# A change to a kernel

A Trainium2 kernel in raw Bass. Each change is traced through the code before it is run; then its result is given, and at the end why.

## The inputs

From the reference program:

~~~python
kernel_name = 'mk_gps_d1_gnn_r32_1caf4e'
~~~

The reference program's inputs, by name, type and shape:

~~~text
x: float32 [3125, 256]
src: int32 [50000]
dst: int32 [50000]
edge_attr_128: float32 [50000, 128]
L0_gnn_W_edge: float32 [128, 256]
L0_gnn_b_edge: float32 [256]
L0_gnn_W1: float32 [256, 256]
L0_gnn_b1: float32 [256]
L0_gnn_W2: float32 [256, 256]
L0_gnn_b2: float32 [256]
L0_gnn_eps: float32 []
L0_gnn_gamma: float32 [256]
L0_gnn_beta: float32 [256]
L0_mix_Wq: float32 [256, 256]
L0_mix_Wkv: float32 [512, 256]
L0_mix_Wproj: float32 [256, 256]
L0_mix_bproj: float32 [256]
L0_ffn_Wr: float32 [256, 8]
L0_ffn_br: float32 [8]
L0_ffn_ln_g: float32 [8, 256]
L0_ffn_ln_b: float32 [8, 256]
L0_ffn_W1: float32 [8, 256, 1024]
L0_ffn_b1: float32 [8, 1024]
L0_ffn_W2: float32 [8, 1024, 256]
L0_ffn_b2: float32 [8, 256]
~~~

## The kernel

This version passes the check below. Parts that the changes do not touch are left out, as marked.

~~~python
import concourse.bass as bass
from concourse import mybir
from contextlib import ExitStack
F32 = mybir.dt.float32
F32R = mybir.dt.float32r
I32 = mybir.dt.int32
ALU = mybir.AluOpType
ACT = mybir.ActivationFunctionType
AX = mybir.AxisListType
PE = mybir.EngineType.PE
DVE = mybir.EngineType.DVE
ACT_ENGINE = mybir.EngineType.Activation
POOL = mybir.EngineType.Pool
P = 128
NODES, DIM = 3125, 256
# ... lines 16 to 19 left out
TILE = 125
TILES = NODES // TILE
CHUNK_TILES = 5
CHUNKS = TILES // CHUNK_TILES
GT = 6
GROUP = GT * P
GROUPS = -(-EDGES // GROUP)
TAIL = EDGES - (GROUPS - 1) * GROUP
PAIRS = GT // 2
PIECES = 4
DEN0 = 2 * TILES + 1
# ... lines 31 to 35 left out
NODES_PAD = COLS * COL_CHUNKS
# ... lines 37 to 48 left out
CONST_DMAS = 10
# ... lines 50 to 65 left out
def build(nc, a, out):
    with ExitStack() as ctx:
# ... lines 68 to 78 left out
        qT = sb("qT", [P, HALVES, NODES_PAD])
# ... lines 80 to 94 left out
        ea = view(work, 0, 2, GT, EDGE_DIM)
        xg_work = view(work, 1536, 2, GT, DIM)
        xg = [xg_work[:, 0], xg_work[:, 1]]
        msg = view(work, 4608, 2, GT, DIM)
        onehot = view(work, 7680, 2, GT, P)
# ... lines 100 to 136 left out
        relT = sb("relT", [P, GROUPS, GT])
        srcT = sb("srcT", [P, GROUPS, GT], I32)
        idx_cur = sb("idx_cur", [P, GT], I32)
# ... lines 140 to 143 left out
        eaT = sb("eaT", [P, 2, GT, P])
# ... lines 145 to 168 left out
        iota_f = sb("iota_f", [P, P])
# ... lines 170 to 172 left out
        below = sb("below", [P, P])
        ones = sb("ones", [P, P])
        blocks = sb("blocks", [P, P])
        st = sb("st", [P, TILES, 6])
        ln = sb("ln", [P, 8, TILES])
        ek = sb("ek", [P, DIM])
        k_t = sb("k_t", [P, DIM])
        v_t = sb("v_t", [P, HALVES, P + 2])
        eq = sb("eq", [P, HALVES, TILE])
        rq = sb("rq", [P, HALVES, TILE])
        rk = sb("rk", [P, DIM])
        ctxT = sb("ctxT", [P, HALVES, P])
        ctx_m = sb("ctx_m", [P, HALVES, P])
        ksum_m = sb("ksum_m", [P, HALVES, P])
        attn_w = sb("attn_w", [P, HALVES, DIM])
        bn = sb("bn", [P, HALVES, COL_CHUNKS, 6])
        mv = sb("mv", [P, HALVES, 2])
        bns = sb("bns", [P, 4, HALVES])
        logits = sb("logits", [P, TILES, EXPERTS])
        rs = sb("rs", [P, 10, TILES])
        rsi = sb("rsi", [P, 4, TILES], I32)
        ex = sb("ex", [P, 6, EXPERTS])
        exi = sb("exi", [P, EXPERTS], I32)
        tokid = sb("tokid", [P, TILES])
        tokid_i = sb("tokid_i", [P, TILES], I32)
        slot_f = sb("slot_f", [P, 3, LIST])
        tok_i = sb("tok_i", [P, LIST], I32)
        row_i = sb("row_i", [P, LIST], I32)
        ej = sb("ej", [P, 2, SLOTS])
        ej_i = sb("ej_i", [1, SLOTS + 8], I32)
        first_i = sb("first_i", [1, EXPERTS], I32)
        more_i = sb("more_i", [1, 1], I32)
        tokc = sb("tokc", [P, TOKS], I32)
        rowc = sb("rowc", [P, 2], I32)
        banks = ctx.enter_context(nc.psum_tensor("banks", [P, 8 * 512], F32))
# ... lines 208 to 213 stand in the diff
        xT_ps = sem("xT_ps")
        xT_copied = sem("xT_copied")
        wc_sum = sem("wc_sum")
        wc_ready = sem("wc_ready")
        xw_done = sem("xw_done")
        xw_copied = sem("xw_copied")
        xw_T = sem("xw_T")
        xw_scaled = sem("xw_scaled")
        top_ready = sem("top_ready")
        top_T = sem("top_T")
        miss_known = sem("miss_known")
        small_in = sem("small_in")
        ids_in = sem("ids_in")
        pool_chain = sem("pool_chain")
        pool_passed = sem("pool_passed")
        consts_made = sem("consts_made")
        dve_chain = sem("dve_chain")
        var_ready = sem("var_ready")
        sd_ready = sem("sd_ready")
        ln_ready = sem("ln_ready")
        xn_ready = sem("xn_ready")
        rows_ready = sem("rows_ready")
        rows_stored = [sem(f"rows_stored{i}") for i in range(STAGES)]
        ids_memset = sem("ids_memset")
        rel_ready = sem("rel_ready")
        ids_T = sem("ids_T")
        tables_ready = sem("tables_ready")
        wT_ready = sem("wT_ready")
        wT_copied = sem("wT_copied")
        ea_in = [sem(f"ea_in{u}") for u in range(2)]
        idx_ready = sem("idx_ready")
        h_zero = sem("h_zero")
        xg_in = [[sem(f"xg_in{u}_{q}") for q in range(PAIRS)] for u in range(NB)]
        eaT_ps = sem("eaT_ps")
        eaT_ready = sem("eaT_ready")
        e_ready = sem("e_ready")
        sums_done = sem("sums_done")
        msg_ready = sem("msg_ready")
        onehot_ready = sem("onehot_ready")
# ... lines 253 to 258 left out
        mx_kv_out = sem("mx_kv_out")
        mx_k = sem("mx_k")
        mx_q = sem("mx_q")
        mx_q_out = sem("mx_q_out")
        mx_qT = sem("mx_qT")
        mx_ctx = sem("mx_ctx")
# ... lines 265 to 340 left out
        def by_half(b):
            return b[:, 0:HALVES * P].rearrange("p (h c) -> p h c", h=HALVES)[:, :, 0:TILE]
# ... lines 343 to 348 left out
        def load_edges(sp, g, n, u, fresh):
            if not fresh:
                sp.wait_ge(eaT_ps, n - 1)
            rows = a["edge_attr_128"][bass.ds(g * GROUP, GROUP), :].rearrange("(p j) d -> p (j d)", j=GT)
            sp.dma_start(ea[:, u].rearrange("p j d -> p (j d)"), rows).then_inc(ea_in[u], 16)
        def load_tail(sp, n, u):
            sp.wait_ge(eaT_ps, n - 1)
            sp.dma_start(ea[0:TAIL, u, 0], a["edge_attr_128"][(GROUPS - 1) * GROUP:EDGES, :]).then_inc(ea_in[u], 16)
        def transpose_edges(pe, n, r, u, fresh=False, tiles=GT):
# ... lines 358 to 377 left out
        def aggregate_tail(pe, n, u):
            pe.wait_ge(agg_copied, n)
            pe.wait_ge(agg_read, n)
            pe.wait_ge(onehot_ready, n + 1)
            pe.wait_ge(msg_ready, PAIRS * (n + 1))
            nc.tensor.matmul(bank[5][:, 0:DIM], onehot[:, u, 0], msg[:, u, 0], start=True, stop=True).then_inc(agg_ready, 1)
        def aggregate(pe, n, u, fresh=False):
            if not fresh:
                pe.wait_ge(agg_copied, n)
                pe.wait_ge(agg_read, n)
            pe.wait_ge(onehot_ready, n + 1)
            for j in range(GT):
                if j % 2 == 0:
                    pe.wait_ge(msg_ready, PAIRS * n + j // 2 + 1)
                last = nc.tensor.matmul(bank[5][:, 0:DIM], onehot[:, u, j], msg[:, u, j], start=(j == 0), stop=(j == GT - 1))
            last.then_inc(agg_ready, 1)
        def turn_window(pe, n):
            pe.wait_ge(agg_copied, n + 1)
            pe.wait_ge(agg_read, n)
            for h in range(HALVES):
                last = nc.tensor.transpose(bank[5][:, DIM + h * P:DIM + (h + 1) * P], agg[:, h * P:(h + 1) * P], ident[:])
            last.then_inc(agg_T, 1)
        def copy_window(act, n):
            act.wait_ge(agg_ready, n + 1)
            act.wait_ge(agg_T, n)
            nc.scalar.copy(agg, bank[5][:, 0:DIM]).then_inc(agg_copied, 1)
        def copy_edges(act, n, u, fresh, alone=0):
            act.wait_ge(eaT_ps, n + 1)
            if not fresh:
                act.wait_ge(e_ready, PAIRS * (n - 1 + alone))
            nc.scalar.copy(eaT[:, u].rearrange("p (b k) c -> p b (k c)", b=2), eaT_out).then_inc(eaT_ready, 1)
        def copy_tail(act, n, u):
            act.wait_ge(eaT_ps, n + 1)
            act.wait_ge(e_ready, PAIRS * (n - 1))
            nc.scalar.copy(eaT[:, u, 0], eaT_out[:, 0, 0:P]).then_inc(eaT_ready, 1)
        def relu_tail(act, n, u):
            act.wait_ge(sums_done, PAIRS * (n + 1))
            nc.scalar.activation(msg[:, u, 0], msg[:, u, 0], ACT.Relu).then_inc(msg_ready, PAIRS)
        def relu_messages(act, n, u):
            for q in range(PAIRS):
                act.wait_ge(sums_done, PAIRS * n + q + 1)
                nc.scalar.activation(msg[:, u, 2 * q:2 * q + 2], msg[:, u, 2 * q:2 * q + 2], ACT.Relu
                                     ).then_inc(msg_ready, 1)
        def mark_window(dve, g, u):
# ... lines 422 to 427 stand in the diff
        def add_tail(dve, n, r, b, u):
            dve.wait_ge(e_ready, PAIRS * (n + 1))
            dve.wait_ge(xg_in[b][0], 32 * r + 16)
            nc.vector.tensor_tensor(msg[:, u, 0], bank[2][:, 0:DIM], xg[b][:, 0], ALU.add).then_inc(sums_done, PAIRS)
        def add_nodes(dve, n, r, b, u):
            for q in range(PAIRS):
                dve.wait_ge(e_ready, PAIRS * n + q + 1)
                dve.wait_ge(xg_in[b][q], 32 * (r + 1))
                nc.vector.tensor_tensor(msg[:, u, 2 * q:2 * q + 2],
                                        bank[2 + q][:].rearrange("p (k c) -> p k c", k=2),
                                        xg[b][:, 2 * q:2 * q + 2], ALU.add).then_inc(sums_done, 1)
        def add_window(dve, n, start, mixed, fresh=False):
            dve.wait_ge(agg_T, n + 1)
            if not fresh:
                dve.wait_ge(agg_read, n)
            dve.wait_ge(mx_h, mixed)
            w = hT[:, :, bass.ds(start, WINDOW)]
            nc.vector.tensor_tensor(w, bank[5][:, DIM:2 * DIM].rearrange("p (h c) -> p h c", h=HALVES),
                                    w, ALU.add).then_inc(agg_read, 1)
        def mixed_by(n):
            return min(TILES, n // 2 + 1)
        def rounds_of(b):
            return len(range(b, GROUPS, NB))
        def raw_piece(i):
            e, q = i // W_PIECES, i % W_PIECES
            first = HALVES * HIDDEN // W_PIECE
            if q < first:
                k, c = q * W_PIECE // HIDDEN, q * W_PIECE % HIDDEN
                return a["L0_ffn_W1"][e][k * P:(k + 1) * P, c:c + W_PIECE], raw[i % RAWS]
            rows = W_PIECE // DIM * P
            return (a["L0_ffn_W2"][e][(q - first) * rows:(q - first + 1) * rows, :].rearrange("(c p) d -> p c d", p=P),
                    raw[i % RAWS].rearrange("p (c d) -> p c d", d=DIM))
        def load_raw(sp, i):
            if i >= RAWS:
                sp.wait_ge(raw_low, i - RAWS + 1)
            d, s = raw_piece(i)
# ... lines 464 to 486 left out
        def _(sp):
# ... lines 488 to 492 left out
            for name, t in (("dst", dst_i), ("src", src_i)):
# ... lines 494 to 496 left out
                sp.dma_start(t[GROUPS - 1:GROUPS, 0:TAIL], v[full:EDGES].unsqueeze(0)).then_inc(ids_in, 16)
# ... lines 498 to 519 left out
            assert len(loads) == CONST_DMAS
# ... lines 521 to 526 left out
            for n in range(2, GROUPS - 1):
                load_edges(sp, n, n, n % 2, False)
                with nc.allow_non_contiguous_dma(reason="small columns of constants"):
                    for s, d in loads[2 * (n - 2):2 * (n - 1)]:
                        sp.dma_start(s, d).then_inc(consts_in, 16)
# ... lines 532 to 600 left out
        def _(pool):
# ... lines 602 to 621 left out
            nc.gpsimd.memset(qT[:, :, NODES:NODES_PAD], 0.0).then_inc(consts_made, 1)
# ... lines 623 to 627 left out
            for n in range(GROUPS):
                rows, tiles = (P, GT) if n < GROUPS - 1 else (TAIL, 1)
# ... lines 630 to 637 left out
            with pool.If(again > 0):
                with pool.Fori(0, WINDOWS) as w:
                    with pool.Fori(0, GROUPS) as g:
# ... lines 641 to 648 left out
                        for j in range(GT):
# ... lines 650 to 654 left out
            for c in range(1, CHUNKS):
                pool.wait_ge(y_relu, 2 * c + 2)
                nc.gpsimd.tensor_tensor(y_cur[c], y_cur[c], qT[:, :, c * CHUNK_TILES * TILE:(c + 1) * CHUNK_TILES * TILE],
# ... lines 658 to 703 left out
        def _(pe):
# ... lines 705 to 714 left out
            def x_route(c):
# ... lines 716 to 719 left out
                for j, (a0, n) in enumerate(((0, SPLIT), (SPLIT, CHUNK_TILES - SPLIT))):
                    first = XROWS - EXPERTS - (j * CHUNKS + c) * EXPERTS
                    for h in range(HALVES):
                        last = nc.tensor.matmul(bank[7][0:XROWS, 0:n * TILE], wc_rows[:, h, first:first + XROWS],
                                                qT[:, h, lo + a0 * TILE:lo + (a0 + n) * TILE], start=(c == 0 and j == 0 and h == 0),
                                                stop=(c == CHUNKS - 1), skip_group_check=True)
                last.then_inc(xw_done, 1)
            pe.wait_ge(small_in, 32)
            for k in range(HALVES):
                last = nc.tensor.matmul(bank[3][:, 0:EXPERTS], ones[:], wr[:, k], start=(k == 0), stop=(k == 1))
            last.then_inc(wc_sum, 1)
            pe.wait_ge(rel_ready, 1)
            nc.tensor.transpose(bank[6][0:1, 0:GROUPS], gstat[:, 0:1], ident[0:GROUPS, 0:GROUPS])
            for j in range(GT):
                nc.tensor.transpose(bank[4][:, j * GROUPS:(j + 1) * GROUPS], rel[:, j:GROUP:GT], ident[0:GROUPS, 0:GROUPS])
            nc.tensor.transpose(bank[4][:, GT * GROUPS:(GT + 1) * GROUPS], rel[:, 0:P], ident[0:GROUPS, 0:GROUPS])
            for j in range(GT):
                nc.tensor.transpose(bank[5][:, j * GROUPS:(j + 1) * GROUPS], src_f[:, j:GROUP:GT], ident[0:GROUPS, 0:GROUPS])
            nc.tensor.transpose(bank[5][:, GT * GROUPS:(GT + 1) * GROUPS], src_f[:, 0:P], ident[0:GROUPS, 0:GROUPS]).then_inc(ids_T, 1)
            x_transpose(0)
            x_route(0)
            x_transpose(1)
            x_transpose(2)
            x_route(1)
            pe.wait_ge(weights_in, WEIGHT_DMAS * 16)
            pe.wait_ge(tables_ready, 5)
            for rb in range(8):
                for k in range(HALVES):
                    if rb < 2:
                        o = bank[3][:, k * 256 + rb * P:k * 256 + (rb + 1) * P]
                    elif rb < 6:
                        o = bank[4 + k][:, (rb - 2) * P:(rb - 1) * P]
                    else:
                        o = bank[6][:, k * 256 + (rb - 6) * P:k * 256 + (rb - 5) * P]
                    last = nc.tensor.transpose(o, w_natural[:, rb, k * P:(k + 1) * P], ident[:])
            last.then_inc(wT_ready, 1)
            x_transpose(3)
            x_route(2)
            x_transpose(4)
            x_route(3)
# ... lines 760 to 773 stand in the diff
                                                qT[:, k, t * TILE:(t + 1) * TILE], start=(k == 0), stop=(k == 1))
                last.then_inc(mx_q, 1)
            def mix_context(t):
                pe.wait_ge(mx_k, t + 1)
                if t == 0:
                    pe.wait_ge(xw_copied, 1)
                for h in range(HALVES):
                    last = nc.tensor.matmul(bank[7][:, h * (P + 2):h * (P + 2) + P + 1], k_t[0:TILE, h * P:(h + 1) * P],
                                            v_t[0:TILE, h, 0:P + 1], start=(t == 0 and h == 0), stop=(t == TILES - 1),
                                            skip_group_check=True)
# ... lines 784 to 790 stand in the diff
            def attn_weights():
                pe.wait_ge(attn_w_copied, 1)
                for h in range(HALVES):
                    last = nc.tensor.matmul(bank[7][:, h * DIM:(h + 1) * DIM], ctxT[:, h], wpT[:, h], start=True, stop=True)
                last.then_inc(attn_w_ps, 1)
            def attn_den(c):
                if c == 0:
                    pe.wait_ge(attn_w_copied, 2)
                    pe.wait_ge(mx_qT, TILES)
                if c >= 1:
                    pe.wait_ge(den_out, 2 * c)
                if c >= 2:
                    pe.wait_ge(ao_ready, 2 * c - 2)
                for h in range(HALVES):
                    last = nc.tensor.matmul(bank[6 + h][:, 0:COLS], ksum_m[:, h], qT[:, h, c * COLS:(c + 1) * COLS],
                                            start=True, stop=True)
                last.then_inc(den_ps, 1)
            def attn_out(c):
                pe.wait_ge(qn_ready, c + 1)
                pe.wait_ge(den_out, 2 * min(c + 2, COL_CHUNKS))
                if c >= 1:
                    pe.wait_ge(ao_ready, 2 * c)
                for o in range(HALVES):
                    for h in range(HALVES):
                        last = nc.tensor.matmul(bank[6 + o][:, 0:COLS], attn_w[:, h, o * P:(o + 1) * P], qn[:, h],
                                                start=(h == 0), stop=(h == 1))
                    last.then_inc(ao_ps, 1)
            pe.wait_ge(xT_copied, 3 * CHUNKS)
            transpose_group(0)
            x_route(4)
            pe.wait_ge(wT_copied, 4)
            for n in range(GROUPS):
                if n >= 2:
                    turn_window(pe, n - 2)
                if n + 1 < GROUPS:
                    transpose_group(n + 1)
                if n < GROUPS - 1:
                    embed_edges(pe, n, n % 2, n == 0)
                else:
                    embed_tail(pe, n, n % 2)
# ... lines 831 to 838 stand in the diff
                    if n % 2 == 0:
                        mix_kv(n // 2)
                    else:
# ... lines 842 to 848 stand in the diff
                    attn_out((n - DEN0 - 3) // 2)
            turn_window(pe, GROUPS - 2)
            aggregate_tail(pe, GROUPS - 1, (GROUPS - 1) % 2)
            turn_window(pe, GROUPS - 1)
            again = pe.value_load(miss_i[0:1, 0:1], min_val=0, max_val=1)
            with pe.If(again > 0):
                pe.wait_ge(pass_tables, 3)
                for j in range(GT):
                    nc.tensor.transpose(bank[4][:, j * GROUPS:(j + 1) * GROUPS], rel[:, j:GROUP:GT], ident[0:GROUPS, 0:GROUPS])
                nc.tensor.transpose(bank[4][:, GT * GROUPS:(GT + 1) * GROUPS], rel[:, 0:P], ident[0:GROUPS, 0:GROUPS]).then_inc(pass_T, 1)
                pe.wait_ge(pass_done, 1)
                with pe.Fori(0, WINDOWS) as w:
                    with pe.Fori(0, GROUPS) as g:
                        n = (w + 1) * GROUPS + g
                        transpose_edges(pe, n, n - GROUPS + GROUPS // 2, 0).then_inc(eaT_ps, 1)
                        embed_edges(pe, n, 0)
                        aggregate(pe, n, 0)
                        turn_window(pe, n)
            with pe.Else():
                pe.nop()
            pe.wait_ge(edges_done, 1)
            def mlp1_first():
                for o in range(HALVES):
                    for k in range(HALVES):
                        last = nc.tensor.matmul(bank[o][:, 0:COLS], w1[:, k, o * P:(o + 1) * P], hT[:, k, 0:COLS],
                                                start=(k == 0), stop=(k == 1))
                    last.then_inc(z1_ps, 1)
            def mlp1(c, u):
                pe.wait_ge(w12_low, 2)
                pe.wait_ge(h_low, c)
                for o in range(HALVES):
                    pe.wait_ge(z1_ready, 2 * (c - 1) + o + 1)
                    for k in range(HALVES):
                        for m, (w, h) in enumerate(((w1_hi, h_hi), (w1_lo, h_hi), (w1_hi, h_lo))):
                            last = nc.tensor.matmul(bank[o][:, 0:COLS], w[:, k, o * P:(o + 1) * P], h[:, u, k],
                                                    start=(k == 0 and m == 0), stop=(k == 1 and m == 2))
# ... lines 885 to 907 left out
            def y_turn(q):
# ... lines 909 to 911 left out
                elif b == 0:
# ... lines 913 to 933 left out
            zeros = eq[:].rearrange("p h c -> p (h c)")
# ... lines 935 to 1025 left out
        def _(act):
# ... lines 1027 to 1030 left out
                for d, s in node_rows(a["x"], xs[:, c * CHUNK_TILES:(c + 1) * CHUNK_TILES], c):
                    act.dma_start(s, d).then_inc(x_in[c], 16)
            act.wait_ge(consts_made, 12)
            def normalise_x(r, chunks):
                lo, hi = chunks[0] * CHUNK_TILES, (chunks[-1] + 1) * CHUNK_TILES
                act.wait_ge(var_ready, r + 1)
                nc.scalar.activation(ln[0:TILE, 3, lo:hi], ln[0:TILE, 2, lo:hi], ACT.Sqrt).then_inc(sd_ready, 1)
                act.wait_ge(ln_ready, r + 1)
                for t in range(lo, hi):
                    nc.scalar.activation(xs[0:TILE, t], xs[0:TILE, t], ACT.Identity, bias=ln[0:TILE, 5, t:t + 1],
                                         scale=ln[0:TILE, 4, t:t + 1]).then_inc(xn_ready, 1)
            def copy_xT(c):
                act.wait_ge(xT_ps, c + 1)
                for b, m in enumerate((2, 2, 1)):
                    t = c * CHUNK_TILES + 2 * b
                    nc.scalar.copy(qT[:, :, t * TILE:(t + m) * TILE].rearrange("p h (m c) -> p h m c", m=m),
                                   bank[b][:, 0:m * HALVES * TILE].rearrange("p (m h c) -> p h m c", m=m, h=HALVES)
                                   ).then_inc(xT_copied, 1)
            normalise_x(0, LEAD[0])
            copy_xT(0)
            normalise_x(1, LEAD[1])
            copy_xT(1)
            normalise_x(2, LEAD[2])
            copy_xT(2)
            act.wait_ge(wT_ready, 1)
            nc.scalar.copy(wqT[:], bank[3][:].rearrange("p (k c) -> p k c", k=2)).then_inc(wT_copied, 1)
            for k in range(2):
                nc.scalar.copy(wkvT[:, k], bank[4 + k][:]).then_inc(wT_copied, 1)
            nc.scalar.copy(wpT[:], bank[6][:].rearrange("p (k c) -> p k c", k=2)).then_inc(wT_copied, 1)
            for c in range(3, CHUNKS):
                copy_xT(c)
            act.wait_ge(xn_ready, TILES)
            nc.scalar.preload_act_table(ACT.Exp)
            def mix_kv(t):
                act.wait_ge(mx_kv, t + 1)
                if t >= 1:
# ... lines 1067 to 1073 stand in the diff
                act.wait_ge(mx_q, t + 1)
# ... lines 1075 to 1081 stand in the diff
                               ).then_inc(attn_w_copied, 1)
            def copy_attn_w():
                act.wait_ge(attn_w_ps, 2)
                nc.scalar.copy(attn_w[:], bank[7][:].rearrange("p (h c) -> p h c", h=2)).then_inc(attn_w_copied, 1)
            def attn_den(c):
                act.wait_ge(den_ps, c + 1)
                if c >= 2:
                    act.wait_ge(qn_ready, c - 1)
                for h in range(HALVES):
                    nc.scalar.activation(dinv[:, c % 2, h], bank[6 + h][:, 0:COLS],
                                         ACT.Identity, bias=tiny[:]).then_inc(den_out, 1)
            def attn_bias(c):
                for o in range(HALVES):
                    act.wait_ge(ao_ps, 2 * c + o + 1)
                    nc.scalar.activation(qT[:, o, c * COLS:(c + 1) * COLS], bank[6 + o][:, 0:COLS], ACT.Identity,
                                         bias=cvec[:, BPROJ, o:o + 1]).then_inc(ao_ready, 1)
            def copy_group(n):
                if n < GROUPS - 1:
                    copy_edges(act, n, n % 2, n < 2)
                else:
                    copy_tail(act, n, n % 2)
            copy_group(0)
            act.wait_ge(xw_done, CHUNKS)
            nc.scalar.copy(xw[:], bank[7][0:XROWS, 0:SPLIT * TILE]).then_inc(xw_copied, 1)
            for n in range(GROUPS):
                if n + 1 < GROUPS:
                    copy_group(n + 1)
                if 1 <= n <= 2 * TILES:
                    if n % 2 == 1:
# ... lines 1111 to 1119 stand in the diff
                    attn_den((n - DEN0 - 1) // 2)
                if n >= DEN0 + 4 and (n - DEN0 - 4) % 2 == 0:
                    attn_bias((n - DEN0 - 4) // 2)
                if n >= 1:
                    copy_window(act, n - 1)
                if n < GROUPS - 1:
# ... lines 1126 to 1131 stand in the diff
                    act.wait_ge(weights_in, WEIGHT_DMAS * 16)
                    nc.scalar.copy(w1_hi[:], w1[:]).then_inc(w12_high, 1)
                if n == 6:
                    nc.scalar.copy(w2_hi[:], w2[:]).then_inc(w12_high, 1)
            copy_window(act, GROUPS - 1)
            again = act.value_load(miss_i[0:1, 0:1], min_val=0, max_val=1)
            with act.If(again > 0):
                with act.Fori(0, WINDOWS) as w:
                    with act.Fori(0, GROUPS) as g:
                        n = (w + 1) * GROUPS + g
                        copy_edges(act, n, 0, False, 1)
                        relu_messages(act, n, 0)
                        copy_window(act, n)
            with act.Else():
                act.nop()
            def high_h(c, u):
                if c == 1:
                    act.wait_ge(edges_done, 1)
                if c >= 3:
                    act.wait_ge(z1_ps, 2 * (c - 2) + 2)
                nc.scalar.copy(h_hi[:, u], hT[:, :, c * COLS:(c + 1) * COLS]).then_inc(h_high, 1)
            def mlp1(c, u):
                for o in range(HALVES):
                    act.wait_ge(z1_ps, 2 * c + o + 1)
                    if c >= 2:
                        act.wait_ge(z_low, 2 * (c - 2) + o + 1)
                    nc.scalar.activation(z1[:, u, o], bank[o][:, 0:COLS], ACT.Relu, bias=cvec[:, B1, o:o + 1]
                                         ).then_inc(z1_ready, 1)
            def mlp2(c):
                for o in range(HALVES):
                    act.wait_ge(z2_ps, 2 * c + o + 1)
                    nc.scalar.activation(hT[:, o, c * COLS:(c + 1) * COLS], bank[2 + o][:, 0:COLS], ACT.Identity,
                                         bias=cvec[:, B2, o:o + 1]).then_inc(z2_ready, 1)
            high_h(1, 1)
            mlp1(0, 0)
            for c in range(1, COL_CHUNKS):
# ... lines 1168 to 1177 left out
            for c in range(CHUNKS):
                for o in range(HALVES):
                    nc.scalar.activation(y_cur[c][:, o], hT[:, o, c * CHUNK_TILES * TILE:(c + 1) * CHUNK_TILES * TILE],
                                         ACT.Relu, bias=bns[:, 3, o:o + 1], scale=bns[:, 2, o:o + 1]).then_inc(y_relu, 1)
# ... lines 1182 to 1259 left out
        def _(dve):
# ... lines 1261 to 1286 left out
            def add_bias(c):
# ... lines 1288 to 1290 left out
                nc.vector.tensor_tensor(table_stage[0:TILE, c % STAGES], xs[0:TILE, c * CHUNK_TILES:(c + 1) * CHUNK_TILES],
                                        b_edge[0:TILE].unsqueeze(1).to_broadcast([TILE, CHUNK_TILES, DIM]), ALU.add
# ... lines 1293 to 1296 left out
            nc.vector.scalar_tensor_tensor(out=wc, in0=bank[3][:, 0:EXPERTS].unsqueeze(1).to_broadcast([P, HALVES, EXPERTS]),
# ... lines 1298 to 1310 left out
            step(nc.vector.tensor_copy(iota_f[:], iota_i[:]))
            dve.wait_ge(ids_T, 1)
            tail = slice((GT + 1) * GROUPS - 1, (GT + 1) * GROUPS)
            nc.vector.tensor_copy(srcT[:], bank[5][:, 0:GT * GROUPS].rearrange("p (j g) -> p g j", j=GT)
                                  ).then_inc(tables_ready, 1)
            nc.vector.tensor_copy(relT[:], bank[4][:, 0:GT * GROUPS].rearrange("p (j g) -> p g j", j=GT)
                                  ).then_inc(tables_ready, 1)
            nc.vector.tensor_copy(base_row[:, 0:GROUPS], bank[6][0:1, 0:GROUPS]).then_inc(tables_ready, 1)
            dve.wait_ge(tables_ready, 3)
            nc.vector.tensor_copy(srcT[:, GROUPS - 1, 0:1], bank[5][:, tail]).then_inc(tables_ready, 1)
            nc.vector.tensor_copy(relT[:, GROUPS - 1, 0:1], bank[4][:, tail]).then_inc(tables_ready, 1)
            norm_of_x(2, LEAD[2])
            for c in range(1, CHUNKS - 1):
                add_bias(c)
            add_bias(CHUNKS - 1)
            dve.wait_ge(weights_in, WEIGHT_DMAS * 16)
            step(nc.vector.tensor_scalar(eps1[:], eps1[:], 1.0, None, ALU.add))
            step(nc.vector.tensor_copy(part_f[:], part_i[:]))
            step(nc.vector.tensor_copy(tokid[:], tokid_i[:]))
            step(nc.vector.scalar_tensor_tensor(out=span, in0=dst_f, scalar=float(FAR), in1=rel,
                                                op0=ALU.is_lt, op1=ALU.mult))
            nc.vector.tensor_reduce(gstat[:, 1:2], span, AX.X, ALU.max).then_inc(top_ready, 1)
            dve.wait_ge(top_T, 1)
            step(nc.vector.tensor_reduce(gstat[0:1, 3:4], bank[6][0:1, 0:GROUPS], AX.X, ALU.max))
            nc.vector.tensor_scalar(miss_i[:], gstat[0:1, 3:4], float(WINDOW), None, ALU.is_ge).then_inc(miss_known, 1)
            dve.wait_ge(miss_known, 1)
            def mix_h(t):
                if t >= 2:
                    dve.wait_ge(agg_read, 2 * t - 3)
                w = hT[:, :, t * TILE:(t + 1) * TILE]
                nc.vector.scalar_tensor_tensor(out=w, in0=qT[:, :, t * TILE:(t + 1) * TILE], scalar=eps1[:], in1=w,
                                               op0=ALU.mult, op1=ALU.add).then_inc(mx_h, 1)
            def h_group(n):
                if n % 2 == 0 and n < 2 * TILES:
                    if n // 2 % CHUNK_TILES == 0:
                        dve.wait_ge(xT_copied, 3 * (n // 2 // CHUNK_TILES + 1))
                    mix_h(n // 2)
            def mix_k(t):
# ... lines 1349 to 1359 stand in the diff
                for h in range(HALVES):
                    c = bank[7][:, h * (P + 2):h * (P + 2) + P + 1]
                    nc.vector.tensor_tensor(ctx_m[:, h], c[:, 0:P], blocks[:], ALU.mult).then_inc(ctx_masked, 1)
                    nc.vector.tensor_scalar(ksum_m[:, h], blocks[:], c[:, P:P + 1], None, ALU.mult
                                            ).then_inc(ctx_masked, 1)
            def attn_inverse(c, k):
                n = COLS // 2
                d = dinv[:, c % 2, k // 2, k % 2 * n:(k % 2 + 1) * n]
                dve.wait_ge(den_out, 2 * c + 2)
                nc.vector.reciprocal(d, d).then_inc(den_inv, 1)
            def attn_norm(c):
                dve.wait_ge(den_inv, PIECES * (c + 1))
                if c >= 1:
                    dve.wait_ge(ao_ps, 2 * c)
                nc.vector.scalar_tensor_tensor(out=qn, in0=dinv[:, c % 2], scalar=1e6,
                                               in1=qT[:, :, c * COLS:(c + 1) * COLS],
                                               op0=ALU.min, op1=ALU.mult).then_inc(qn_ready, 1)
            def windows_from(g):
                return nc.values_load_multi_w_load_instructions(base_row[0:1, g:g + GT], engines=(DVE,), min_val=0,
                                                                max_val=NODES - 1)[1]
            dve.wait_ge(h_zero, 1)
            h_group(0)
            for n in range(GROUPS):
                if n + 1 < GROUPS:
                    h_group(n + 1)
                last = n == GROUPS - 1
                if n >= 2:
                    add_window(dve, n - 2, starts[(n - 2) % GT], mixed_by(n + 1), n == 2)
                if n >= 2:
# ... lines 1389 to 1398 stand in the diff
                if last:
# ... lines 1400 to 1405 stand in the diff
                    round_low(dve, n - 3)
                if n == 5:
                    dve.wait_ge(w12_high, 1)
                    nc.vector.tensor_tensor(w1_lo[:], w1[:], w1_hi[:].bitcast(F32), ALU.subtract).then_inc(w12_low, 1)
# ... lines 1410 to 1419 stand in the diff
                        attn_norm(c)
            for n in range(GROUPS - 2, GROUPS):
                add_window(dve, n, starts[n % GT], TILES)
            round_low(dve, SPLITS - 1)
            again = dve.value_load(miss_i[0:1, 0:1], min_val=0, max_val=1)
            with dve.If(again > 0):
                nc.vector.tensor_scalar(rel, rel, float(WINDOW), None, ALU.is_ge).then_inc(pass_tables, 1)
                dve.wait_ge(pass_tables, 1)
                nc.vector.scalar_tensor_tensor(out=rel, in0=dst_f, scalar=float(4 * FAR), in1=rel,
                                               op0=ALU.add, op1=ALU.mult).then_inc(pass_tables, 1)
                dve.wait_ge(pass_tables, 2)
                nc.vector.tensor_scalar(rel, rel, float(4 * FAR), None, ALU.subtract).then_inc(pass_tables, 1)
                dve.wait_ge(pass_tables, 3)
                dve.wait_ge(pass_T, 1)
                nc.vector.tensor_copy(relT[:, 0:GROUPS - 1],
                                      bank[4][:, 0:GT * GROUPS].rearrange("p (j g) -> p g j", j=GT)[:, 0:GROUPS - 1]
                                      ).then_inc(pass_tables, 1)
                nc.vector.memset(relT[:, GROUPS - 1], -4.0 * FAR).then_inc(pass_tables, 1)
                dve.wait_ge(pass_tables, 5)
                nc.vector.tensor_copy(relT[:, GROUPS - 1, 0:1], bank[4][:, (GT + 1) * GROUPS - 1:(GT + 1) * GROUPS]
                                      ).then_inc(pass_done, 1)
                with dve.Fori(0, WINDOWS) as w:
                    dve.wait_ge(pass_done, w + 1)
                    dve.sem_inc(pass_begun, 1)
                    with dve.Fori(0, GROUPS) as g:
                        n = (w + 1) * GROUPS + g
                        mark_window(dve, g, 0)
                        add_nodes(dve, n, n - GROUPS + rounds_of(0), 0, 0)
                        add_window(dve, n, w * WINDOW, TILES)
                    nc.vector.tensor_scalar(relT[:], relT[:], float(WINDOW), None, ALU.subtract).then_inc(pass_done, 1)
                dve.wait_ge(agg_read, (WINDOWS + 1) * GROUPS)
            with dve.Else():
                dve.nop()
            dve.wait_ge(agg_read, GROUPS)
            nc.vector.memset(eq[:], 0.0).then_inc(edges_done, 1)
            def low_h(c, u):
# ... lines 1456 to 1496 left out
            dve.wait_ge(consts_in, CONST_DMAS * 16)
            step(nc.vector.tensor_scalar(part_f[:], part_f[:], float(NODES), None, ALU.add))
            step(nc.vector.tensor_scalar(tokid[:], tokid[:], 1.0, None, ALU.add))
            step(nc.vector.tensor_scalar(ex[:, 0], iota_f[:, 0:EXPERTS], -1.0, float(EXPERTS), ALU.mult, ALU.add))
# ... lines 1501 to 1504 left out
            for j, (lo, n) in enumerate(((0, SPLIT), (SPLIT, CHUNK_TILES - SPLIT))):
                part = bank[7][0:TILE, 0:n * XROWS].rearrange("p (k j c e) -> p j c k e", k=n, j=2, c=CHUNKS)[:, j]
                nc.vector.tensor_tensor(lg[:, :, lo:lo + n], part,
                                        sd0[:, :, lo:lo + n].unsqueeze(3).to_broadcast([TILE, CHUNKS, n, EXPERTS]), ALU.mult
# ... lines 1509 to 1511 left out
            nc.vector.tensor_tensor(y_cur[0], y_cur[0], qT[:, :, 0:CHUNK_TILES * TILE], ALU.add).then_inc(y_first, 1)
# ... lines 1513 to 1534 left out
            by_t = lambda v: v.unsqueeze(2).to_broadcast([TILE, TILES, EXPERTS])
            by_e = lambda v: v.unsqueeze(1).to_broadcast([TILE, TILES, EXPERTS])
# ... lines 1537 to 1547 left out
            for s, src in ((0, lg), (1, R[:, 3])):
# ... lines 1549 to 1554 left out
                step(nc.vector.tensor_tensor(R[:, 4], src, by_t(S[:, s]), ALU.is_equal))
                step(nc.vector.tensor_tensor(R[:, 4], R[:, 4], by_e(ex[0:TILE, 0]), ALU.mult))
                step(nc.vector.tensor_reduce(S[:, 6], R[:, 4], AX.X, ALU.max))
                step(nc.vector.tensor_tensor(R[:, s], R[:, 4], by_t(S[:, 6]), ALU.is_equal))
# ... lines 1559 to 1581 left out
            step(nc.vector.tensor_tensor(R[:, 3:5], R[:, 0:2], R[:, 5].unsqueeze(1).to_broadcast([TILE, 2, TILES, EXPERTS]),
# ... lines 1583 to 1589 left out
            def mark_slots(c, u, fresh):
# ... lines 1591 to 1594 left out
                for s in range(2):
                    narrow = [TILE, CHUNK_TILES, LIST]
                    nc.vector.tensor_tensor(oh[0:TILE, u, s], iota_f[0:TILE, 0:LIST].unsqueeze(1).to_broadcast(narrow),
                                            S[:, s, ts_].unsqueeze(2).to_broadcast(narrow), ALU.is_equal
                                            ).then_inc(oh_made, 1)
                for s in range(2):
                    dve.wait_ge(oh_made, 2 * c + s + 1)
                    nc.vector.tensor_tensor(oa[0:TILE, u, s * CHUNK_TILES:(s + 1) * CHUNK_TILES, 0:LIST], oh[0:TILE, u, s],
                                            tokid[0:TILE, ts_].unsqueeze(2).to_broadcast(narrow), ALU.mult
                                            ).then_inc(ids_marked, 1)
                for s in range(2):
                    wide = [TILE, CHUNK_TILES, P]
                    nc.vector.tensor_tensor(ob[0:TILE, u, s * CHUNK_TILES:(s + 1) * CHUNK_TILES],
                                            iota_f[0:TILE].unsqueeze(1).to_broadcast(wide),
                                            S[:, 8 + s, ts_].unsqueeze(2).to_broadcast(wide), ALU.is_equal
# ... lines 1610 to 1612 left out
            for e in range(1, EXPERTS):
                step(nc.vector.scalar_tensor_tensor(out=ej[0:1, 0], in0=iota_f[0:1, 0:SLOTS], scalar=ex[0:1, 5, e:e + 1],
# ... lines 1615 to 1622 left out
            step(nc.vector.tensor_scalar(slot_f[:, 0], slot_f[:, 0], 0.0, part_f[:], ALU.is_equal, ALU.mult))
# ... lines 1624 to 1705 left out
~~~

## The check

Each version is built for the chip and then run in the instruction-level simulator with its race detector on. The run must end, and the outputs must be finite and agree with the reference within bounds. A version can fail by a data race, a semaphore race, a deadlock, NaN or inf, wrong values, a read of memory that it has not written, or a refusal by the build. The simulator fills memory that was never written with NaN and refuses most reads of bytes that still belong to an earlier tile.

## Change 1, to the kernel above

~~~diff
--- before.py
+++ after.py
@@ -208,6 +208,7 @@
         bank = [banks[:, i * 512:(i + 1) * 512] for i in range(8)]
         pair01 = banks[:, 0:2 * 512].rearrange("p (b c) -> p b c", b=2)
         eaT_out = pair01[:, :, 0:3 * P]
+        numbers = bank[7][:, 3 * P:4 * P]
         x_in = [sem(f"x_in{c}") for c in range(CHUNKS)]
         consts_in = sem("consts_in")
         weights_in = sem("weights_in")
@@ -422,6 +423,10 @@
             nc.vector.tensor_tensor(onehot[:, u], iota_f[:].unsqueeze(1).to_broadcast([P, GT, P]),
                                     relT[:, bass.ds(g, 1)].rearrange("p a j -> p (a j)").unsqueeze(2).to_broadcast([P, GT, P]),
                                     ALU.is_equal).then_inc(onehot_ready, 1)
+        def mark_from_psum(dve, g, u):
+            dve.wait_ge(mx_ctx, g // 2)
+            nc.vector.tensor_tensor(onehot[:, u], numbers.unsqueeze(1).to_broadcast([P, GT, P]),
+                                    relT[:, g].unsqueeze(2).to_broadcast([P, GT, P]), ALU.is_equal).then_inc(onehot_ready, 1)
         def mark_tail(dve, u):
             nc.vector.tensor_scalar(onehot[:, u, 0], iota_f[:], relT[:, GROUPS - 1, 0:1], None, ALU.is_equal
                                     ).then_inc(onehot_ready, 1)
@@ -760,14 +765,16 @@
             def transpose_group(n):
                 transpose_edges(pe, n, n // 2, n % 2, n == 0, GT if n < GROUPS - 1 else 1).then_inc(eaT_ps, 1)
             def mix_kv(t):
-                pe.wait_ge(mx_q_out, 2 * t)
                 if t == 0:
                     pe.wait_ge(miss_known, 1)
+                else:
+                    pe.wait_ge(mx_qT, t)
                 for k in range(HALVES):
                     last = nc.tensor.matmul(bank[6][0:TILE, :], qT[:, k, t * TILE:(t + 1) * TILE], wkvT[:, k], start=(k == 0), stop=(k == 1))
                 last.then_inc(mx_kv, 1)
             def mix_q(t):
                 pe.wait_ge(mx_kv_out, 3 * t + 3)
+                pe.wait_ge(mx_k, t + 1)
                 for o in range(HALVES):
                     for k in range(HALVES):
                         last = nc.tensor.matmul(bank[6][:, o * P:o * P + TILE], wqT[:, k, o * P:(o + 1) * P],
@@ -784,7 +791,7 @@
                 last.then_inc(mx_ctx, 1)
             def context_transpose():
                 pe.wait_ge(ctx_masked, 4)
-                pe.wait_ge(mx_q_out, 2 * TILES)
+                pe.wait_ge(mx_qT, TILES)
                 for h in range(HALVES):
                     last = nc.tensor.transpose(bank[6][:, h * P:(h + 1) * P], ctx_m[:, h], ident[:])
                 last.then_inc(attn_w_ps, 1)
@@ -831,8 +838,8 @@
                 if n == 0:
                     pe.wait_ge(top_ready, 1)
                     nc.tensor.transpose(bank[6][0:1, 0:GROUPS], gstat[:, 1:2], ident[0:GROUPS, 0:GROUPS]).then_inc(top_T, 1)
-                if n == 2 * TILES:
-                    context_transpose()
+                if n == DEN0:
+                    attn_weights()
                 if n >= 1:
                     aggregate(pe, n - 1, (n - 1) % 2, n == 1)
                 if n < 2 * TILES:
@@ -842,7 +849,7 @@
                         mix_q(n // 2)
                         mix_context(n // 2)
                 if n == 2 * TILES:
-                    attn_weights()
+                    context_transpose()
                 if n >= DEN0 and (n - DEN0) % 2 == 0 and (n - DEN0) // 2 < COL_CHUNKS:
                     attn_den((n - DEN0) // 2)
                 if n >= DEN0 + 3 and (n - DEN0 - 3) % 2 == 0:
@@ -1067,7 +1074,7 @@
                     act.wait_ge(mx_k, t)
                     act.wait_ge(mx_ctx, t)
                 nc.scalar.activation(ek[0:TILE], bank[6][0:TILE, 0:DIM], ACT.Exp).then_inc(mx_kv_out, 1)
-                nc.scalar.activation(rk[0:TILE], bank[6][0:TILE, 0:DIM], ACT.Relu).then_inc(mx_kv_out, 1)
+                nc.scalar.activation(bank[6][0:TILE, 0:DIM], bank[6][0:TILE, 0:DIM], ACT.Relu).then_inc(mx_kv_out, 1)
                 nc.scalar.copy(v_t[0:TILE, :, 0:P], bank[6][0:TILE, DIM:2 * DIM].rearrange("p (h c) -> p h c", h=HALVES)
                                ).then_inc(mx_kv_out, 1)
             def mix_q(t):
@@ -1075,7 +1082,7 @@
                 if t >= 1:
                     act.wait_ge(mx_qT, t)
                 nc.scalar.activation(eq[:], by_half(bank[6]), ACT.Exp).then_inc(mx_q_out, 1)
-                nc.scalar.activation(rq[:], by_half(bank[6]), ACT.Relu).then_inc(mx_q_out, 1)
+                nc.scalar.activation(by_half(bank[6]), by_half(bank[6]), ACT.Relu).then_inc(mx_q_out, 1)
             def copy_context():
                 act.wait_ge(attn_w_ps, 1)
                 nc.scalar.copy(ctxT[:], bank[6][:, 0:HALVES * P].rearrange("p (h c) -> p h c", h=HALVES)
@@ -1111,9 +1118,6 @@
                         mix_kv(n // 2)
                     else:
                         mix_q(n // 2 - 1)
-                if n == 2 * TILES:
-                    act.wait_ge(consts_in, CONST_DMAS * 16)
-                    copy_context()
                 if n == DEN0:
                     copy_attn_w()
                 if n > DEN0 and (n - DEN0 - 1) % 2 == 0 and (n - DEN0 - 1) // 2 < COL_CHUNKS:
@@ -1126,6 +1130,9 @@
                     relu_messages(act, n, n % 2)
                 else:
                     relu_tail(act, n, n % 2)
+                if n == 2 * TILES:
+                    act.wait_ge(consts_in, CONST_DMAS * 16)
+                    copy_context()
                 if n >= 2:
                     round_high(act, n - 2)
                 if n == 4:
@@ -1349,11 +1356,11 @@
                 dve.wait_ge(mx_kv_out, 3 * t + 3)
                 if t >= 1:
                     dve.wait_ge(mx_ctx, t)
-                nc.vector.scalar_tensor_tensor(out=k_t[0:TILE], in0=ek[0:TILE], scalar=1.0, in1=rk[0:TILE],
+                nc.vector.scalar_tensor_tensor(out=k_t[0:TILE], in0=ek[0:TILE], scalar=1.0, in1=bank[6][0:TILE, 0:DIM],
                                                op0=ALU.min, op1=ALU.add).then_inc(mx_k, 1)
             def mix_q(t):
                 dve.wait_ge(mx_q_out, 2 * t + 2)
-                nc.vector.scalar_tensor_tensor(out=qT[:, :, t * TILE:(t + 1) * TILE], in0=eq[:], scalar=1.0, in1=rq[:],
+                nc.vector.scalar_tensor_tensor(out=qT[:, :, t * TILE:(t + 1) * TILE], in0=eq[:], scalar=1.0, in1=by_half(bank[6]),
                                                op0=ALU.min, op1=ALU.add).then_inc(mx_qT, 1)
             def mask_context():
                 dve.wait_ge(mx_ctx, TILES)
@@ -1389,10 +1396,17 @@
                     dve.wait_ge(agg_ready, n - 1)
                 if last:
                     mark_tail(dve, n % 2)
+                elif n < 2 or n > 2 * TILES:
+                    mark_window(dve, n, n % 2)
                 else:
-                    mark_window(dve, n, n % 2)
+                    if n == 2:
+                        dve.wait_ge(mx_ctx, 1)
+                        step(nc.vector.tensor_copy(numbers, iota_f[:]))
+                    mark_from_psum(dve, n, n % 2)
                 if n % 2 == 1 and n < 2 * TILES:
                     mix_k(n // 2)
+                if n == 2 * TILES:
+                    mask_context()
                 c, late = (n - DEN0 - 1) // 2, (n - DEN0 - 1) % 2
                 if 0 <= c < COL_CHUNKS and not last:
                     attn_inverse(c, 2 * late)
@@ -1400,6 +1414,8 @@
                     add_tail(dve, n, n // NB, n % NB, n % 2)
                 else:
                     add_nodes(dve, n, n // NB, n % NB, n % 2)
+                if n % 2 == 0 and 2 <= n <= 2 * TILES:
+                    mix_q(n // 2 - 1)
                 if n >= 1 and (n - 1) % GT == 0:
                     starts = windows_from(n - 1)
                 if n >= 3:
@@ -1410,10 +1426,6 @@
                 if n == 7:
                     dve.wait_ge(w12_high, 2)
                     nc.vector.tensor_tensor(w2_lo[:], w2[:], w2_hi[:].bitcast(F32), ALU.subtract).then_inc(w12_low, 1)
-                if n % 2 == 0 and 2 <= n <= 2 * TILES:
-                    mix_q(n // 2 - 1)
-                if n == 2 * TILES:
-                    mask_context()
                 if 0 <= c < COL_CHUNKS and not last:
                     attn_inverse(c, 2 * late + 1)
                     if late:
~~~

### Trace

1. Hunks in order.
   - `numbers = bank[7][:, 3 * P:4 * P]` names columns 384 to 511 of bank 7.
   - `mark_from_psum` waits `mx_ctx >= g // 2`, reads `numbers` and `relT`, and writes `onehot[:, u]`.
   - PE `mix_kv` swaps its `mx_q_out` wait for `mx_qT >= t`; PE `mix_q` gains `mx_k >= t + 1`.
   - `context_transpose` waits `mx_qT` 25 instead of `mx_q_out` 50.
   - `context_transpose` moves to the end of PE trip 50, and `attn_weights` to trip 51 before `aggregate(50)`.
   - ACT writes both relus back into bank 6 in place of `rk` and `rq`.
   - ACT `copy_context` moves behind `relu_messages(50)`.
   - DVE `mix_k` and `mix_q` read bank 6.
   - DVE fills `numbers` at trip 2 and marks from it in trips 2 to 50; `mask_context` and `mix_q` move earlier in their trips.

2. Operands. `numbers` is [128,128], broadcast to [128,6,128]; `relT[:, g]` is [128,6], broadcast along the last dim. The output `onehot[:, u]` is [128,6,128]. Each changed DVE instruction has at most one PSUM input (`numbers`, or bank 6 beside `ek`/`eq` in SBUF), which the Trainium skill's PSUM page allows: at most one tensor input from PSUM. Every PSUM write by ACT or DVE is fp32, a 4-byte dtype, and a 4-byte dtype is what that page requires. GpSimd touches none of it. Shapes agree: `bank[6][0:TILE, 0:DIM]` is [125,256] like `ek[0:TILE]`, and `by_half` gives [128,2,125] like `eq`.

3. Who fills `numbers` before its first read? At trip 2, `step(nc.vector.tensor_copy(numbers, iota_f[:]))` precedes `mark_from_psum(2)`. `iota_f` was made by an earlier `step`. The body of `step` is left out, but the passing code chains dependent DVE instructions through it, such as `R[:, 4]` written and then read. The marks start at n=2, and n<2 keeps `iota_f`.

4. Do matmuls overwrite `numbers`? `mix_context` writes columns 0 to 128 and 130 to 258, below 384. Its only start is at t=0, before `mx_ctx` reaches 1, hence before the fill. Clearing bits leaves data alone, DVE writes do not set bits, and no accumulating matmul names columns 384 to 511. `x_route` and the `xw` copy also use bank 7, but `mix_context(0)` waits `xw_copied`. The values therefore persist through trip 50.

5. Can PE write bank 7 while DVE marks? Disjoint columns do not help, because collisions go by bank and quadrant. Trip 2: mark waits `mx_ctx >= 1`, so `mix_context(0)` is over. `mix_context(1)` waits `mx_k >= 2`, given by DVE `mix_k(1)` at trip 3, which stands behind `mark_from_psum(2)`, the fill and `mark_from_psum(3)` (that one waits `mx_ctx >= 1`). Middle, t=12: marks 24 and 25 wait 12, and `mix_context(12)` waits `mx_k` 13, issued after mark 25. Last: mark 50 waits 25, the final count. VectorE's queue is strict FIFO, and the DRAIN holds the next op until the pipe is empty, so a completed `mix_k` stands after the marks' reads. The bank alternates cleanly.

6. After trip 50, `attn_weights` overwrites all of bank 7. It waits `attn_w_copied >= 1`, from `copy_context`, behind `attn_w_ps` 1, behind `context_transpose`, behind `ctx_masked >= 4`. Those four come from `mask_context`, queued after mark 50. Trips 51 and later call `mark_window` or `mark_tail`, so no mark meets the overwritten columns.

7. Bank 6, k and v phase. `mix_kv(t)` fills it; ACT reads for Exp, writes Relu over the same 256 columns, then copies v from columns 256 to 511. Does Relu overwrite what Exp still reads? Both sit on ACT's strict FIFO queue with equal elementwise order, and Relu follows Exp, so its write likely trails the read; no wait or drain stands between the two. The v copy uses other columns. DVE `mix_k` waits `mx_kv_out >= 3t+3`, after all three. PE `mix_q(t)` now waits both `mx_kv_out` and `mx_k >= t+1`, so the DVE read ends before PE overwrites.

8. Bank 6, q phase. ACT waits `mx_q >= t+1`, does Exp and then Relu in place; DVE waits `mx_q_out >= 2t+2`; the next `mix_kv(t+1)` waits `mx_qT >= t+1`. That implies both ACT instructions, so losing the `mx_q_out` wait costs nothing. At t=0 bank 6's earlier reader is covered by `miss_known`. At the end, `context_transpose` waits `mx_qT` 25. `attn_den(0)` next takes bank 6, after `attn_w_copied` 2, hence after `copy_context` read it. `eq` and `ek` keep their `mx_qT` and `mx_k` guards.

9. Deadlock, even trip 2t. PE stops at `mix_kv(t)` on `mx_qT >= t`, from DVE `mix_q(t-1)` after `add_nodes(2t)`. That needs `embed_edges(2t)`, earlier in the same PE trip, and `mx_q_out` 2t from ACT trip 2t. ACT first needs `transpose_group(2t+1)`, also before `mix_kv(t)`, and `mx_q >= t` from PE trip 2t-1. DVE's `add_window(2t-2)` needs the turn at the head of PE trip 2t. The mark needs `mx_ctx >= t`, from PE trip 2t-1. No cycle.

10. Odd trip 2t+1. PE `mix_q(t)` waits `mx_k >= t+1`. DVE's `add_window(2t-1)` needs that PE trip's first turn; `agg_ready >= 2t` came from PE trip 2t; the mark needs `mx_ctx >= t`, already met; `mx_kv_out` comes from ACT trip 2t+1, whose `copy_group(2t+2)` needs the transpose ahead of `mix_q`. At t=0 no mark waits. This closes too.

11. Trips 50 and 51. PE 50: turn, `transpose_group(51)`, embed, `aggregate(49)`, then `context_transpose`. DVE 50: mark, `mask_context`, `add_nodes(50)`, `mix_q(24)`; none needs `context_transpose`. ACT 50: `mix_q(24)`, `copy_window(49)`, fed by `aggregate(49)`, relus, then `copy_context`. PE 51's `attn_weights` waits on that, and ACT's `copy_attn_w` waits `attn_w_ps` 2, reached before PE's `aggregate(50)`. `aggregate(50)` has its messages from ACT 50. `consts_in` is fed by SP in early trips. No cycle.

12. Arithmetic: relu(x)+min(exp x,1) is unchanged, indices 0 to 127 are exact in fp32, and `mix_h(t)` reads `qT` on DVE trips before `mix_q(t)` rewrites it.

13. Weighing. The riskiest new access is the DVE read of `numbers` in the bank where PE accumulates; `mx_ctx >= g // 2` on one side and `mx_k >= t + 1` on the other close it. A small doubt remains over how the simulator treats DVE data inside a bank with an open accumulation group, and over the in-place Relu. No fault was found; a pass is forecast.

Verdict before the run: it passes the check (chance of passing: 84 in 100).

### Result

The version passed the check. It also gave the right result on a Trainium2 chip.

## Why change 1 passed

A near version failed with a data race:

~~~text
PsumBankConflict: PSUM bank conflict (core 0): Activation READ(banks) and the earlier DVE WRITE(banks) both use PSUM bank 0, partitions 0-31, and nothing orders them: the earlier instruction is DVE instruction #90 and engine Activation is only synchronized with DVE instructions through #88.
Prior Instruction I-10582 : DVE TensorCopy wait:S[eaT_ps]>=4 out=[dt.float32@banks_set+384:[[4096, 128], [1, 128]]] in=[dt.float32@iota_f_set:[[128, 128], [1, 128]]]  update:S[dve_chain]++1
Current Instruction I-8574 : ACT TensorCopy wait:S[e_ready]>=6 out=[dt.float32@eaT_set+768:[[1536, 128], [1, 768]]] in=[dt.float32@banks_set:[[4096, 128], [512, 2], [1, 384]]]  update:S[eaT_ready]++1
~~~

From that version to this one:

~~~diff
--- before.py
+++ after.py
@@ -209,5 +209,5 @@
         pair01 = banks[:, 0:2 * 512].rearrange("p (b c) -> p b c", b=2)
         eaT_out = pair01[:, :, 0:3 * P]
-        numbers = pair01[:, 0, 3 * P:4 * P]
+        numbers = bank[7][:, 3 * P:4 * P]
         x_in = [sem(f"x_in{c}") for c in range(CHUNKS)]
         consts_in = sem("consts_in")
@@ -425,5 +425,5 @@
                                     ALU.is_equal).then_inc(onehot_ready, 1)
         def mark_from_psum(dve, g, u):
-            dve.wait_ge(eaT_ps, g + 2)
+            dve.wait_ge(mx_ctx, g // 2)
             nc.vector.tensor_tensor(onehot[:, u], numbers.unsqueeze(1).to_broadcast([P, GT, P]),
                                     relT[:, g].unsqueeze(2).to_broadcast([P, GT, P]), ALU.is_equal).then_inc(onehot_ready, 1)
@@ -764,6 +764,4 @@
             x_route(3)
             def transpose_group(n):
-                if n >= 4:
-                    pe.wait_ge(onehot_ready, n - 1)
                 transpose_edges(pe, n, n // 2, n % 2, n == 0, GT if n < GROUPS - 1 else 1).then_inc(eaT_ps, 1)
             def mix_kv(t):
@@ -1399,9 +1397,9 @@
                 if last:
                     mark_tail(dve, n % 2)
-                elif n < 2:
+                elif n < 2 or n > 2 * TILES:
                     mark_window(dve, n, n % 2)
                 else:
                     if n == 2:
-                        dve.wait_ge(eaT_ps, n + 2)
+                        dve.wait_ge(mx_ctx, 1)
                         step(nc.vector.tensor_copy(numbers, iota_f[:]))
                     mark_from_psum(dve, n, n % 2)
~~~

The riskiest place is `numbers`: DVE reads it from bank 7 while PE accumulates the context there. Disjoint columns do not separate them; the PSUM skill page makes bank × quadrant the unit of conflict. Two waits alternate the engines.

- `mark_from_psum` waits `mx_ctx >= g // 2`, so marks 24 and 25 follow `mix_context(11)`.
- `mix_context(12)` waits `mx_k >= 13`, which DVE's `mix_k(12)` gives only after mark 25.

ACT stays out of bank 7 throughout: its `xw` copy precedes `mix_context(0)` through `xw_copied`, and `copy_attn_w` follows `mask_context`, which is queued after mark 50. From trip 51 `mark_window` reads `iota_f` again.

The near version put `numbers` in bank 0, at column 384. There `dve.wait_ge(eaT_ps, n + 2)` released the fill at `eaT_ps` 4. The same count releases ACT's `copy_edges` for group 3, whose other wait is `e_ready>=6`. The message names that pair: the DVE TensorCopy at `banks_set+384` and the ACT read of columns 0 to 383 in banks 0 and 1, with ACT synchronised only through DVE #88 against #90. PE's guard on `onehot_ready` did not order ACT. Moving the bank and waiting on `mx_ctx` removes that reader. That the bank 0 marks would also clash with ACT is likely, but the message does not name them.

The trace in hindsight. The forecast was right. Step 5 decided it, with steps 4 and 6: `mx_ctx` and `mx_k` order PE against the marks, and bank 7 is reused only after mark 50. Its counts recompute correctly.

Step 5 is false in "the DRAIN holds the next op until the pipe is empty": the VectorE page says a next op that is not held starts earlier. The strict FIFO queue in the same step carries the order.

Step 3 rested on the left-out body of `step`. Step 13's doubts about DVE data in a bank with an open accumulation group and the in-place Relu are settled for this version: the simulator check passed and the chip run separately gave the right result.

To carry over. When a constant is placed in spare columns of a PSUM bank, list every engine that touches that bank during its life and find a wait each way between each pair. A count that releases two engines at once orders neither against the other.
